# A change to a kernel

A Trainium2 kernel in raw Bass. Each change is traced through the code before it is run; then its result is given, and at the end why.

## The inputs

From the reference program:

~~~python
kernel_name = 'mk_adaln_d1_jaxref_r4_ee8f5a'
_drawn_inputs = setup_inputs
def setup_inputs(seed: int=0):
    np.random.seed(seed)
    _w = jnp.asarray
    def _L0_attn_setup():
        import jax, jax.numpy as jnp
        import numpy as np
        DIM = 256
        HEADS = 16
        HEAD_DIM = DIM // HEADS
        SCALE = float(HEAD_DIM ** (-0.25))
        ROPE_BASE = 10000.0
        def apply_rope(x):
            B, N, H, D = x.shape
            half = D // 2
            inv_freq = 1.0 / ROPE_BASE ** (jnp.arange(half, dtype=jnp.float32) / half)
            freqs = jnp.arange(N, dtype=jnp.float32)[:, None] * inv_freq[None, :]
            cos = jnp.cos(freqs)[None, :, None, :].astype(x.dtype)
            sin = jnp.sin(freqs)[None, :, None, :].astype(x.dtype)
            x1, x2 = (x[..., :half], x[..., half:])
            return jnp.concatenate([x1 * cos - x2 * sin, x1 * sin + x2 * cos], axis=-1)
        key = jax.random.key(seed)
        k1, k2, k3 = jax.random.split(key, 3)
        x = jax.random.normal(k1, (4, 1024, DIM), dtype=jnp.float32)
        w_qkv = jax.random.normal(k2, (DIM, 3 * DIM), dtype=jnp.float32) * 0.02
        w_out = jax.random.normal(k3, (DIM, DIM), dtype=jnp.float32) * 0.02
        return {'x': x, 'w_qkv': w_qkv, 'w_out': w_out}
    _L0_attn_in = _L0_attn_setup()
    def _L0_ffn_setup():
        import jax, jax.numpy as jnp
        import numpy as np
        B, S, D, H, E = (2, 512, 256, 1024, 8)
        key = jax.random.key(seed)
        k0, k1, k2, k3 = jax.random.split(key, 4)
        x = jax.random.normal(k0, (B, S, D), dtype=jnp.float32)
        router_w = jax.random.normal(k1, (E, D), dtype=jnp.float32) * 0.02
        w1 = jax.random.normal(k2, (E, D, H), dtype=jnp.float32) * 0.02
        w2 = jax.random.normal(k3, (E, H, D), dtype=jnp.float32) * 0.02
        return {'x': x, 'router_w': router_w, 'w1': w1, 'w2': w2}
    _L0_ffn_in = _L0_ffn_setup()
    _L0_c = _w((lambda *s: np.random.randn(*s).astype(np.float32) * 0.05)(8, 256))
    _L0_wmod = _w((lambda *s: np.random.randn(*s).astype(np.float32) * 0.05)(256, 6 * 256) * 256 ** (-0.5))
    _d = {'L0_attn_x': _L0_attn_in['x'], 'L0_attn_w_qkv': _L0_attn_in['w_qkv'], 'L0_attn_w_out': _L0_attn_in['w_out'], 'L0_ffn_router_w': _L0_ffn_in['router_w'], 'L0_ffn_w1': _L0_ffn_in['w1'], 'L0_ffn_w2': _L0_ffn_in['w2'], 'L0_c': _L0_c, 'L0_wmod': _L0_wmod}
    _x0 = _d['L0_attn_x']
    _d['L0_attn_x'] = jax.random.normal(jax.random.fold_in(jax.random.key(seed), 1), (8, 512, 256), dtype=_x0.dtype)
    del _x0
    return _d
def setup_inputs(seed=0):
    import zlib
    import numpy as np
    out = dict(_drawn_inputs(seed))
    spreads = {}
    factors = {'L0_attn_w_qkv': 8.0,
     'L0_attn_w_out': 8.0,
     'L0_ffn_router_w': 3.299,
     'L0_ffn_w1': 2.946,
     'L0_ffn_w2': 2.867,
     'L0_c': 2.839,
     'L0_wmod': 2.832}
    for name, (base, spread) in spreads.items():
        noise = np.random.default_rng([zlib.crc32(name.encode()), seed]).standard_normal(out[name].shape)
        drawn = base * np.exp(spread * noise) if base else spread * noise
        out[name] = jnp.asarray(drawn.astype(out[name].dtype))
    for name, factor in factors.items():
        out[name] = (out[name] * factor).astype(out[name].dtype)
    return out
~~~

## The kernel

This version passes the check below. Parts that the changes do not touch are left out, as marked.

~~~python
from contextlib import ExitStack
import numpy as np
import concourse.bass as bass
from concourse import mybir
ALU = mybir.AluOpType
ACT = mybir.ActivationFunctionType
AX_X = mybir.AxisListType.X
F32 = mybir.dt.float32
F16 = mybir.dt.float16
I32 = mybir.dt.int32
U32 = mybir.dt.uint32
P = 128
B, S, D = 8, 512, 256
NH, HD = 16, 16
E, H = 8, 1024
KT = D // P
MT = H // P
CPB = S // P
NC = B * CPB
T = B * S
VW = HD + 1
HG = 8
EW = KT * H
PIECE = 2 * EW // CPB
CUT = PIECE // 2
MAXB = (2 * T + E * (P - 1)) // P
UC = 8
TB = -(-MAXB // UC) * UC
# ... lines 29 to 32 left out
WS = 64.0
Q_SCALE = float(HD ** -0.25)
# ... lines 35 to 37 left out
ORDER_DVE = (("t1", 4), ("stats", 0), ("mv", 0), ("den", 3), ("xc", 0), ("at", 3), ("h", 0), ("sloq", 1),
             ("m1", 2), ("stl", 1), ("stats2", 4), ("mv2", 4), ("xc2", 4), ("wlo2", 1), ("rope", 0),
             ("kTs", 1), ("vlo", 0), ("h2", 4), ("wlo", 0), ("m0", 1), ("f", 0))
ORDER_POOL = (("x1", 4), ("rs", 0), ("slok", 1), ("hlo", 0), ("ml0", 2), ("alo", 3), ("rs2", 4), ("R", 0),
              ("ml1", 2), ("h2lo", 4))
ORDER_ACT = (("shi", 1), ("mh0", 2), ("ahi", 3), ("hhi", 0), ("h2Te", 5), ("sth", 1), ("hTe", 0), ("qTs", 1),
# ... lines 44 to 50 stand in the diff
        self.n = self.b * unroll + self.c
        self.p = self.c % 2
        self.pairs = self.b * (unroll // 2) + self.c // 2
    def slot(self, count):
        return self.c % count, self.b * (self.unroll // count) + self.c // count
    def back(self, k):
        return At(self.b, self.c - k, self.unroll)
    def inside(self, count):
        return not isinstance(self.n, int) or 0 <= self.n < count
def wait(eng, sem, value, most=None):
    if isinstance(value, int):
        if most is not None:
            value = min(value, most)
        if value <= 0:
            return
    eng.wait_ge(sem, value)
def adaln_block(nc, x, w_qkv, w_out, router_w, w1, w2, c_in, wmod, rope_cos, rope_sin, out):
    ctx = ExitStack()
    with ctx:
        def sb(name, shape, dt=F32):
# ... lines 71 to 82 stand in the diff
        before = sb("before", [P, P], F16)
        ones = sb("ones", [P, P], F16)
        consts = sb("consts", [P, 2])
        eps, minus_half = consts[:, 0:1], consts[:, 1:2]
        cos_t = sb("cos_t", [P, CPB, HD // 2])
        sin_t = sb("sin_t", [P, CPB, 2, HD // 2])
        wqhi = sb("wqhi", [P, KT, 3 * D], F16)
        wqlo = sb("wqlo", [P, KT, 3 * D], F16)
        wohi = sb("wohi", [P, KT, D], F16)
        wolo = sb("wolo", [P, KT, D], F16)
        rwhi = sb("rwhi", [P, KT, E], F16)
        rwlo = sb("rwlo", [P, KT, E], F16)
# ... lines 95 to 97 left out
        logits = sb("logits", [P, E, NC])
        xt = sb("xt", [P, 2 * CPB * D])
# ... lines 100 to 103 left out
        h16 = sb("h16", [P, 2, D], F16)
        hT = sb("hT", [P, 2, D], F16)
        ra = sb("ra", [P, 2 * D])
        rb = sb("rb", [P, 2 * D])
        h = rb[:, 0:D]
        feat = sb("feat", [P, 2 * D])
        v16 = sb("v16", [P, CPB, 2, NH, VW], F16)
        qst = sb("qst", [P, NH, 4, HD], F16)
        kst = sb("kst", [P, NH, 4, HD], F16)
        qstT = sb("qstT", [P, 8 * P], F16)
        kstT = sb("kstT", [P, 8 * P], F16)
        am = sb("am", [P, 2, 2, 4 * P])
        amhi = sb("amhi", [P, 2, 2, 4 * P], F16)
        amlo = sb("amlo", [P, 2, 2, 4 * P], F16)
        state = sb("state", [P, 2, 2, NH * VW], F16)
        den = sb("den", [P, 2, NH])
        attn = ra[:, 0:D]
        a16 = sb("a16", [P, 2, D], F16)
        aT = sb("aT", [P, 2, D], F16)
        x1 = sb("x1", [P, 2, D])
        h2 = sb("h2", [P, D])
        h2_16 = sb("h2_16", [P, 2, 2, D], F16)
        h2T = sb("h2T", [P, 2, D], F16)
# ... lines 127 to 129 left out
        small = feat[:, 0:14 * NC].rearrange("p (k i) -> p k i", k=14)
        slot_i = ra[:, 0:4 * NC].bitcast(I32).rearrange("p (u k i) -> p u k i", u=2, k=2)
        slot_f = ra[:, 4 * NC:8 * NC].rearrange("p (u k i) -> p u k i", u=2, k=2)
        w_q = wqlo[:, :, :].rearrange("p k n -> p (k n)").bitcast(F32)
        block_e, gidx, sidx, cwT = (w_q[:, i * TB:(i + 1) * TB] for i in range(4))
        block_e, gidx, sidx = (t.bitcast(I32) for t in (block_e, gidx, sidx))
        gi = sb("gi", [P, GB], U32)
# ... lines 137 to 143 stand in the diff
        x16 = qstT[:, :].rearrange("p (q n) -> p q n", q=2)
        yw = x1
        b_place = am[:, :, :, :].rearrange("p g o n -> p (g o n)")[:, 0:2 * 4 * P].rearrange(
            "p (w k i t) -> p w k i t", w=2, k=2, i=2)
        b_block = amhi[:, :, :, :].rearrange("p g o n -> p (g o n)").bitcast(F32)[:, 0:2 * 4 * TB].rearrange(
            "p (w k i j) -> p w k i j", w=2, k=2, i=2)
# ... lines 150 to 172 stand in the diff
                            " state sth stl ear sc0 m0 mh0 ml0 sc1 m1 mh1 ml1 pv0 pv1 den rec at ahi alo aT aTe pj"
                            " t1 x1 st2 mv2 ve2 rs2 xc2 h2 h2hi h2lo h2T h2Te lg lge whi wlo wlo2")
        s_x = [sem(f"s_x{c}") for c in range(CPB)]
        s_moda = sem("s_moda")
# ... lines 177 to 183 left out
        s_pool = sem("s_pool")
        s_dve = sem("s_dve")
        s_pe = sem("s_pe")
        s_act = sem("s_act")
# ... lines 188 to 194 stand in the diff
        out_rows = out.rearrange("b s d -> (b s) d")
        w1_v = w1.rearrange("e (k p) h -> p e k h", p=P)
        w2_v = w2.rearrange("e (m p) d -> p e m d", p=P)
        MOD = {k: i * D for i, k in enumerate(("sa", "ca", "ga", "sb", "cb", "gb"))}
        def x_slot(a):
            return xt[:, bass.ds((a.b % 2) * (CPB * D) + a.c * D, D)]
        def own(t, u):
            return t.rearrange("p (j u w) -> p j u w", u=2, w=VW)[64 * u:64 * u + 64, :, u, :]
        def steps_of(order, works):
            def step(a):
                for name, back in order:
                    m = a.back(back)
                    if m.inside(NC):
                        works[name](m)
            return step
        def steps_a(eng, step, after_first=None):
            for c in range(2 * CPB):
                step(At(0, c, CPB))
                if c == 0 and after_first:
                    after_first()
            with eng.Fori(2, B - 1) as b:
                for c in range(CPB):
                    step(At(b, c, CPB))
            for c in range(CPB + LAG_A):
                step(At(B - 1, c, CPB))
        def steps_b(eng, step):
            for c in range(2):
                step(At(0, c, 2))
            with eng.Fori(1, NC // 4 - 1) as b:
                for c in range(2):
                    step(At(b, c, 2))
            for c in range(2):
                step(At(NC // 4 - 1, c, 2))
        def steps_c(eng, step):
            for c in range(UC):
                step(At(0, c, UC))
            with eng.Fori(1, MAXB // UC) as b:
                for c in range(UC):
                    step(At(b, c, UC))
            for c in range(MAXB % UC + LAG_C):
                step(At(MAXB // UC, c, UC))
        class Chain:
            def __init__(self, eng, sem_):
                self.eng, self.sem, self.n = eng, sem_, 0
            def __call__(self, ins):
                self.n += 1
# ... lines 241 to 248 stand in the diff
            eng.sem_inc(s_carry, 1)
        POOL_CONST = 16
        ACT_EXP, ACT_W, ACT_EXP2 = 1, 4, 5
        MOD_BANK = (1, 5, 6)
        PE_T, PE_MOD_A, PE_MOD, PE_RANK, PE_TABLE = 1, 2, 3, 4, 5
        @block.vector
        def _(dve):
# ... lines 256 to 258 left out
            link(v.tensor_scalar(c_exp, c_exp, 1.0, None, ALU.add))
            link(v.reciprocal(c_exp, c_exp))
            link(v.tensor_tensor(c_silu, c_raw, c_exp, ALU.mult))
            marks["silu"] = link.n
            dve.wait_ge(s_pe, PE_T)
            link(v.tensor_copy(cT, bank[0][:, 0:KT * B].rearrange("p (k b) -> p k b", k=KT)))
            rw_ps = bank[0][:, KT * B:KT * (B + E)].rearrange("p (k e) -> p k e", k=KT)
            link(v.tensor_scalar(rwhi[:, :, :], rw_ps, WS, None, ALU.mult))
            link(v.scalar_tensor_tensor(out=rwlo[:, :, :], in0=rw_ps, scalar=WS, in1=rwhi[:, :, :],
                                        op0=ALU.mult, op1=ALU.subtract))
            marks["t"] = link.n
            def modulation(rows):
                for k, add in rows:
                    o = MOD[k]
                    src = bank[MOD_BANK[o // 512]][0:B, o % 512:o % 512 + D]
                    dst = mod_s[o // (4 * D)][:, o % (4 * D):o % (4 * D) + D]
                    if add is None:
                        link(v.tensor_scalar(gate_s, src, 0.0, 2.0, ALU.is_ge, ALU.mult))
                        link(v.tensor_copy(gate_a, src))
                        link(v.scalar_tensor_tensor(out=gate_a, in0=gate_a, scalar=-1.0, in1=gate_a,
                                                    op0=ALU.mult, op1=ALU.max))
                        link(v.tensor_scalar(gate_a, gate_a, GATE_MIN, None, ALU.max))
# ... lines 281 to 293 left out
            def stats(src, k, done):
                v.bn_stats(st[:, k, :], src).then_inc(a_[done], 1)
            def mean_var(m, k, ready, free, done):
                wait(dve, a_[ready], m.n + 1)
                wait(dve, a_[free], m.n)
                carry(dve)
                v.bn_aggr(mv[:, k, :], st[:, k, :]).then_inc(a_[done], 1)
            def centred(src, k, dst, rows, done):
                v.scalar_tensor_tensor(out=dst, in0=src, scalar=mv[:, k, 0:1], in1=rows[:, D:2 * D],
                                       op0=ALU.subtract, op1=ALU.mult).then_inc(a_[done], 1)
            def modulated(m, k, dst, rows, centre, ready, done):
                wait(dve, a_[centre], m.n + 1)
                wait(dve, a_[ready], m.n + 1)
                v.scalar_tensor_tensor(out=dst, in0=dst, scalar=rstd[:, k:k + 1], in1=rows[:, 0:D],
                                       op0=ALU.mult, op1=ALU.add).then_inc(a_[done], 1)
            def low(dst, src, high, done):
                v.tensor_tensor(dst, src, high, ALU.subtract).then_inc(a_[done], 1)
# ... lines 311 to 332 left out
            def rope(m):
# ... lines 334 to 342 left out
                for o in range(2):
                    last = v.tensor_tensor(rbv[:, :, o, :], qk[:, :, 1 - o, :],
                                           sin_t[:, m.c, o:o + 1, :].broadcast_to([P, 2 * NH, half_d]), ALU.mult)
                last.then_inc(a_["rope"], 1)
            def features(m):
                wait(dve, a_["exp"], m.n + 1)
                v.scalar_tensor_tensor(out=feat[:, :], in0=feat[:, :], scalar=1.0, in1=rb[:, :],
                                       op0=ALU.min, op1=ALU.add).then_inc(a_["f"], 1)
# ... lines 351 to 354 left out
            def k_copy(m):
                wait(dve, a_["Tk"], m.n + 1)
                wait(dve, a_["sc1"], m.n)
                v.tensor_copy(kstT[:, :], bank[6][:, :].bitcast(F16)).then_inc(a_["kTs"], 1)
            def mask(m, g):
                wait(dve, a_[f"sc{g}"], m.n + 1)
                wait(dve, a_[f"ml{g}"], m.n)
                for odd in range(2):
                    last = v.tensor_tensor(am[:, g, odd, :].rearrange("p (h t) -> p h t", t=P),
# ... lines 364 to 366 left out
                last.then_inc(a_[f"m{g}"], 1)
# ... lines 368 to 378 left out
            def quotient(m):
# ... lines 380 to 384 left out
                v.tensor_tensor(attn[:, :].rearrange("p (h d) -> p h d", d=HD), sums[:, :, 0:HD],
                                den[:, 1, :].rearrange("p (h u) -> p h u", u=1).broadcast_to([P, NH, HD]),
                                ALU.mult).then_inc(a_["at"], 1)
            def gated(m):
# ... lines 389 to 391 left out
                v.scalar_tensor_tensor(out=x1[:, m.p, :], in0=bank[2][:, 0:D], scalar=1.0 / WS,
                                       in1=mod_g[:, :], op0=ALU.mult, op1=ALU.mult).then_inc(a_["t1"], 1)
# ... lines 394 to 396 left out
            def second_centre(m):
                wait(dve, a_["mv2"], m.n + 1)
                wait(dve, a_["h2lo"], m.n)
                if m.c == 0:
# ... lines 401 to 410 stand in the diff
                "stats": first_stats, "mv": lambda m: mean_var(m, 0, "st", "h", "mv"), "xc": first_centre,
                "h": first_modulated, "vlo": v_low, "rope": rope, "f": features, "sloq": q_low, "kTs": k_copy,
                "m0": lambda m: mask(m, 0), "m1": lambda m: mask(m, 1), "stl": state_low,
# ... lines 414 to 416 left out
                "wlo": lambda m: weights_low(m, 0, "wlo"), "wlo2": lambda m: weights_low(m, 1, "wlo2")}))
            ec = [E, NC]
            def tile(k):
                return stage[:, :, :].rearrange("p q n -> p (q n)")[:, 256 * k:256 * (k + 1)]
            def full(k):
                return tile(k).rearrange("p (e i) -> p e i", e=E)
# ... lines 423 to 432 left out
            start, cnt, nblk, nblk_c, base = (small[:, k, 0:E] for k in range(9, 14))
# ... lines 434 to 441 left out
            link(v.tensor_reduce(rs, over_e(prob), AX_X, ALU.add))
# ... lines 443 to 496 left out
            for c in range(UC - 2, -1, -1):
                link(v.scalar_tensor_tensor(out=digits, in0=digits, scalar=float(E), in1=eight[:, :, c],
                                            op0=ALU.mult, op1=ALU.add))
            G = TB // UC
            link(v.tensor_copy(block_e[:, 0:G], digits))
            link(v.tensor_copy(block_e[:, G:2 * G - 1], eight[:, 0:-1, UC - 1]))
            link(v.tensor_scalar(block_e[:, G:2 * G - 1], block_e[:, G:2 * G - 1], 3 * UC, None,
# ... lines 504 to 506 left out
            def two_chunks(a):
                def slots_of(u, n):
                    return slot_f[:, u, :, bass.ds(2 * a.n, 2)].rearrange("p k (i u) -> p k i u", u=1)\
# ... lines 510 to 522 left out
            link(v.tensor_copy(cwT[:, :], table[:, 1, :]))
            link(v.tensor_scalar(tok, table[:, 0, :], -1.0, None, ALU.add))
            link(v.tensor_scalar(pad, table[:, 0, :], 0.0, float(NOWHERE + 1), ALU.is_equal, ALU.mult))
            link(v.tensor_scalar(gidx[:, :], tok, 0.0, None, ALU.max))
            link(v.tensor_tensor(sidx[:, :], tok, pad, ALU.add))
            def load_gi(m):
# ... lines 529 to 535 stand in the diff
            def step_c(a):
                m = a.back(2)
                if m.inside(MAXB):
# ... lines 539 to 549 stand in the diff
                if m.inside(MAXB):
                    wait(dve, c_["xT"], m.n + 1)
# ... lines 552 to 557 stand in the diff
                        h_ = slice(g * 512, g * 512 + 512)
                        v.tensor_tensor(glo[:, a.p, h_], g32[:, a.p, h_], ghi[:, a.p, h_], ALU.subtract)\
                            .then_inc(c_[done], 1)
            steps_c(dve, step_c)
        @block.gpsimd
        def _(pool):
# ... lines 564 to 568 left out
            link(g.memset(ident[:, :], 0.0))
# ... lines 570 to 574 left out
            for t in (ident, ident16):
# ... lines 576 to 580 left out
            link(g.iota(iota_i[:, :], pattern=[[1, P]], base=0, channel_multiplier=0))
            link(g.tensor_copy(iota_f[:, :], iota_i[:, :]))
            assert link.n == POOL_CONST, link.n
            link(g.iota(tile_i[:, :], pattern=[[P, NC]], base=0, channel_multiplier=0))
            link(g.tensor_copy(tile_f[:, :], tile_i[:, :]))
            link(g.iota(tile_i[:, :], pattern=[[P, NC]], base=1, channel_multiplier=1))
            link(g.tensor_copy(id1[:, :], tile_i[:, :]))
            link(g.iota(iota_i[:, 0:E], pattern=[[-1, E]], base=E, channel_multiplier=0))
            link(g.tensor_copy(rev[:, :], iota_i[:, 0:E]))
            def root(k, ready, mid, done, count):
                wait(pool, ready, count)
                g.tensor_tensor(var[:, k:k + 1], mv[:, k, 1:2], eps[:, :], ALU.add).then_inc(mid, 1)
                wait(pool, mid, count)
                g.tensor_tensor(rstd[:, k:k + 1], var[:, k:k + 1], minus_half[:, :], ALU.pow)\
                    .then_inc(done, 1)
# ... lines 596 to 606 left out
            def low(dst, src, high, done):
                g.tensor_tensor(dst, src, high, ALU.subtract).then_inc(a_[done], 1)
# ... lines 609 to 612 left out
            def h_low(m):
# ... lines 614 to 619 left out
            def k_low(m):
                wait(pool, a_["shi"], m.n + 1)
                f = feat[:, D:2 * D].rearrange("p (h u d) -> p h u d", h=NH, u=1)
                low(kst[:, :, 2:4, :], f.broadcast_to([P, NH, 2, HD]), kst[:, :, 0:2, :], "slok")
            def residual(m):
                wait(pool, a_["t1"], m.n + 1)
                g.tensor_tensor(x1[:, m.p, :], x1[:, m.p, :], x_slot(m), ALU.add).then_inc(a_["x1"], 1)
            def rotated(m):
                wait(pool, a_["rope"], m.n + 1)
                g.tensor_tensor(ra[:, :], ra[:, :], rb[:, :], ALU.add).then_inc(a_["R"], 1)
            steps_a(pool, steps_of(ORDER_POOL, {
                "rs": first_root, "hlo": h_low, "slok": k_low, "R": rotated, "ml0": lambda m: scores_low(m, 0),
# ... lines 632 to 634 left out
            def two_chunks(a):
                i = bass.ds(2 * a.n, 2)
                wait(pool, b_["block"], a.n + 1)
                wait(pool, b_["mm"], a.n - 1)
                for q, val in enumerate((id1[:, i].rearrange("p (k i) -> p k i", k=1).broadcast_to([P, 2, 2]),
                                         small[:, 5:7, i])):
                    last = g.tensor_tensor(b_rhs[:, a.p, :, :, q, :], b_block[:, a.p, :, :, :],
                                           val.rearrange("p k (i u) -> p k i u", u=1).broadcast_to([P, 2, 2, TB]),
                                           ALU.mult)
                last.then_inc(b_["rhs"], 1)
            steps_b(pool, two_chunks)
            pool.wait_ge(s_row[0], 16 * (NC // 2))
            pool.wait_ge(s_row[1], 16 * (NC // 2))
            pool.wait_ge(s_gb, 16)
            pool.wait_ge(s_out[0], 16 * (NC // 2))
# ... lines 650 to 663 stand in the diff
                    wait(pool, s_sc, 16 * m.n)
                    carry(pool)
# ... lines 666 to 674 stand in the diff
        def _(act):
            v = nc.scalar
            def copy(out_, in_, scale=1.0):
                return v.activation(out_, in_, ACT.Copy, scale=scale)
            act.wait_ge(s_ld["c"], 16)
            v.activation(c_exp, c_raw, ACT.Exp, scale=-1.0).then_inc(s_act, 1)
            act.wait_ge(s_ld["wq"], 16 * KT)
            for k in range(KT):
                copy(wqhi[:, k, :], wq_raw[k], WS).then_inc(s_act, 1)
            act.wait_ge(s_ld["wo"], 16)
            copy(wohi[:, :, :], wo_raw, WS).then_inc(s_act, 1)
            act.wait_ge(s_pool, POOL_CONST)
            def parts(t):
                return t.bitcast(F16).rearrange("p (q n) -> p q n", q=2)
            def earlier_done(m):
                prev = m.back(1)
                if prev.inside(NC) and prev.c > 0:
                    wait(act, a_["ear"], (CPB - 1) * prev.b + prev.c)
            def h_high(m):
                wait(act, a_["h"], m.n + 1)
                wait(act, a_["hT"], m.n)
                copy(h16[:, 0, :], h[:, :]).then_inc(a_["hhi"], 1)
            def h_copy(m):
                wait(act, a_["hT"], m.n + 1)
                wait(act, a_["v"], m.n)
                copy(hT[:, :, :], parts(bank[0][:, 0:D])).then_inc(a_["hTe"], 1)
            def v_high(m):
                wait(act, a_["v"], m.n + 1)
                wait(act, a_["pv1"], m.n - CPB + 1)
                copy(v16[:, m.c, 0, :, 0:HD], bank[2][:, 0:D].rearrange("p (h d) -> p h d", d=HD), 1.0 / WS)\
                    .then_inc(a_["vhi"], 1)
            def relu_exp(m):
# ... lines 707 to 710 left out
                v.activation(feat[:, :], ra[:, :], ACT.Exp).then_inc(a_["exp"], 1)
            def stack_high(m):
# ... lines 713 to 719 left out
                copy(kst[:, :, 0:2, :], f[:, 1].broadcast_to([P, NH, 2, HD])).then_inc(a_["shi"], 1)
            def q_copy(m):
# ... lines 722 to 724 left out
                copy(qstT[:, :], bank[3][:, :].bitcast(F16)).then_inc(a_["qTs"], 1)
            def scores_high(m, g):
                wait(act, a_[f"m{g}"], m.n + 1)
                wait(act, a_[f"pv{g}"], m.n)
                copy(amhi[:, g, :, :], am[:, g, :, :]).then_inc(a_[f"mh{g}"], 1)
            def state_high(m):
# ... lines 731 to 734 left out
                copy(own(state[:, m.p, 0, :], 0), own(bank[4][:, 0:NH * VW], 0))
                copy(own(state[:, m.p, 0, :], 1), own(bank[4][:, 0:NH * VW], 1)).then_inc(a_["sth"], 1)
            def attention_high(m):
                wait(act, a_["at"], m.n + 1)
                wait(act, a_["aT"], m.n)
                copy(a16[:, 0, :], attn[:, :]).then_inc(a_["ahi"], 1)
            def attention_copy(m):
                wait(act, a_["aT"], m.n + 1)
                wait(act, a_["pj"], m.n)
                copy(aT[:, :, :], parts(bank[0][:, 0:D])).then_inc(a_["aTe"], 1)
            def h2_high(m):
# ... lines 746 to 748 left out
                copy(h2_16[:, m.p, 0, :], h2[:, :]).then_inc(a_["h2hi"], 1)
            def h2_copy(m):
                wait(act, a_["h2T"], m.n + 1)
                wait(act, a_["lg"], m.n)
                copy(h2T[:, :, :], parts(bank[0][:, 0:D])).then_inc(a_["h2Te"], 1)
            def logits_out(m):
                wait(act, a_["lg"], m.n + 1)
                copy(logits[:, :, bass.ds(m.n, 1)], bank[0][:, 0:E].rearrange("p (e u) -> p e u", u=1), 1.0 / WS)\
# ... lines 757 to 764 stand in the diff
                "ahi": attention_high, "aTe": attention_copy, "h2hi": h2_high, "h2Te": h2_copy,
                "lge": logits_out, "whi": weights_high}))
            act.wait_ge(s_dve, marks["shift"])
# ... lines 768 to 782 stand in the diff
            t = nc.tensor
            def mm3(dst, xhi_, xlo_, whi, wlo, start=True, stop=True):
                t.matmul(dst, xhi_, whi, start=start, stop=False)
                t.matmul(dst, xhi_, wlo, start=False, stop=False)
                return t.matmul(dst, xlo_, whi, start=False, stop=stop)
# ... lines 788 to 790 left out
            for i, src in enumerate((c_silu, rw_raw)):
                for k in range(KT):
                    o = (i * KT + k) * B
                    last = t.transpose(bank[0][:, o:o + B], src[:, k * P:(k + 1) * P], ident[0:B, 0:B])
            last.then_inc(s_pe, 1)
            pe.wait_ge(s_dve, marks["t"])
            pe.wait_ge(s_ld["wmod"], 16 * KT * 3)
            for j in range(3):
                for k in range(KT):
                    last = t.matmul(bank[MOD_BANK[j]][0:B, :], cT[:, k, :], wmod_raw[k][j],
                                    start=(k == 0), stop=(k == KT - 1))
                if j != 1:
                    last.then_inc(s_pe, 1)
            pe.wait_ge(s_dve, marks["wo"])
            def scores(m, g):
# ... lines 806 to 811 left out
                for h_ in range(HG * g, HG * g + HG):
                    j, odd = h_ // 2, h_ % 2
                    rows = slice(64 * odd, 64 * odd + 64)
                    cols = slice(j * P, j * P + P)
                    o = (j % 4) * P
                    last = t.matmul(bank[5 + odd][:, o:o + P], kstT[rows, cols], qstT[rows, cols],
                                    start=True, stop=True)
                last.then_inc(a_[f"sc{g}"], 1)
            def earlier(m):
# ... lines 821 to 824 left out
                for j in range(NH // 2):
                    two = slice(2 * j * VW, (2 * j + 2) * VW)
                    for i in range(2):
                        last = t.matmul(bank[7][:, two], qstT[:, j * P:(j + 1) * P], state[:, 1 - m.p, i, two],
                                        start=(j == i == 0), stop=False, skip_group_check=True)
                last.then_inc(a_["ear"], 1)
            def attend(m, g):
# ... lines 832 to 834 left out
                for h_ in range(HG * g, HG * g + HG):
                    o = bank[7][:, h_ * VW:(h_ + 1) * VW]
                    q = slice(h_ // 2 % 4 * P, (h_ // 2 % 4 + 1) * P)
                    hi, lo = amhi[:, g, h_ % 2, q], amlo[:, g, h_ % 2, q]
# ... lines 839 to 841 left out
                    last = t.matmul(o, lo, vhi, start=False, stop=True, skip_group_check=True)
                last.then_inc(a_[f"pv{g}"], 1)
            def transpose_parts(dst, src, n=2 * KT):
                for j in range(n):
                    last = t.transpose(dst[:, :].bitcast(F16)[:, j * P:(j + 1) * P], src[:, j * P:(j + 1) * P],
                                       ident16[:, :])
                return last
# ... lines 849 to 852 left out
            def product(dst, xT_, whi, wlo, n):
                for k in range(KT):
                    c_k = slice(k * P, (k + 1) * P)
                    last = mm3(dst, xT_[:, 0, c_k], xT_[:, 1, c_k], whi[:, k, n], wlo[:, k, n],
# ... lines 857 to 868 left out
            def v_product(m):
                bank_free(m, ("t1", -4), ("vlo", -1))
                product(bank[2][:, 0:D], hT, wqhi, wqlo, slice(2 * D, 3 * D)).then_inc(a_["v"], 1)
            def qk_product(m):
                wait(pe, a_["hTe"], m.n + 1)
                wait(pe, a_["rope"], m.n)
                product(bank[1][:, :], hT, wqhi, wqlo, slice(0, 2 * D)).then_inc(a_["qk"], 1)
# ... lines 876 to 883 left out
            def state_product(m):
# ... lines 885 to 889 left out
                for j in range(NH // 2):
# ... lines 891 to 893 left out
                    for i in range(2):
                        last = t.matmul(o, k_, v16[:, m.c, i, two, :].rearrange("p h w -> p (h w)"),
                                        start=(m.c == j == i == 0), stop=(i == 1), skip_group_check=True)
                last.then_inc(a_["state"], 1)
# ... lines 898 to 901 left out
            def projection(m):
                wait(pe, a_["aTe"], m.n + 1)
                bank_free(m, ("vlo", 3), ("t1", -1))
                product(bank[2][:, 0:D], aT, wohi, wolo, slice(0, D)).then_inc(a_["pj"], 1)
# ... lines 906 to 909 left out
            def router(m):
                wait(pe, a_["h2Te"], m.n + 1)
                bank_free(m, ("aTe", 2))
                product(bank[0][:, 0:E], h2T, rwhi, rwlo, slice(0, E)).then_inc(a_["lg"], 1)
# ... lines 914 to 918 left out
            flat = stage[:, :, :].rearrange("p q n -> p (q n)")
            sel = flat[:, 5 * 256:5 * 256 + 128].bitcast(F16)
            pe.wait_ge(s_dve, marks["sel"])
            t.matmul(bank[1][:, 0:E * NC], before[:, :], sel, start=True, stop=True)
            t.matmul(bank[2][:, 0:E * NC], ones[:, :], sel, start=True, stop=True).then_inc(s_pe, 1)
            def two_chunks(a):
                wait(pe, b_["place"], a.n + 1)
                wait(pe, b_["rhs"], a.n + 1)
                for j in range(4):
                    k, i = j // 2, j % 2
                    last = t.matmul(bank[7][:, 0:2 * TB], b_place[:, a.p, k, i, :],
# ... lines 930 to 932 left out
                last.then_inc(b_["mm"], 1)
            steps_b(pe, two_chunks)
            pe.wait_ge(b_["mm"], NC // 2)
            pe.sem_inc(s_pe, 1)
            def xT(m):
# ... lines 938 to 944 stand in the diff
            xT(At(0, 0, UC))
            expert = {}
            def step_c(a):
                if a.c == 0 and a.inside(MAXB):
                    digits = pe.value_load(block_e[0:1, bass.ds(a.b, 1)], min_val=0, max_val=E ** (UC + 1) - 1)
                    for c in (*range(UC), -1):
                        expert[c] = digits % E
                        digits = digits // E
                if a.back(-1).inside(MAXB):
                    xT(a.back(-1))
                if a.inside(MAXB):
                    e = expert[a.c]
                    wait(pe, c_["xTe"], a.n + 1)
# ... lines 958 to 989 stand in the diff
            def load_x(a):
                wait(sp, a_["h"], a.n - CPB + 1)
                carry(sp)
                sp.dma_start(x_slot(a), x_rows[bass.ds(a.n * P, P), :]).then_inc(s_x[a.c], 16)
            def load_mod(dst, b, lo, done):
                sp.dma_start(dst[:, :], mod_d[bass.ds(b, 1), lo * D:lo * D + dst.shape[1]].broadcast_to(
                    [P, dst.shape[1]])).then_inc(done, 16)
            def load_piece(a):
                wait(sp, a_["wlo2"], a.n - 1)
                if a.c < KT:
                    src = w1_v[:, bass.ds(a.b, 1), a.c, :].rearrange("p e h -> p (e h)")
                    dst = stage[:, a.p, :]
                else:
                    q = MT // 2
                    src = w2_v[:, bass.ds(a.b, 1), (a.c - KT) * q:(a.c - KT + 1) * q, :].rearrange(
                        "p e m d -> p (e m) d")
                    dst = stage[:, a.p, :].rearrange("p (m d) -> p m d", m=q)
                carry(sp)
                sp.dma_start(dst, src).then_inc(s_w[a.p], 16)
            sp.dma_start(c_raw, c_in).then_inc(s_ld["c"], 16)
            for k in range(KT):
                for j in range(3):
                    sp.dma_start(wmod_raw[k][j], wmod[k * P:(k + 1) * P, 512 * j:512 * j + 512])\
                        .then_inc(s_ld["wmod"], 16)
            sp.dma_start(rw_raw, router_w).then_inc(s_ld["rw"], 16)
            load_x(At(0, 0, CPB))
            load_x(At(0, 1, CPB))
            for k in range(KT):
                sp.dma_start(wq_raw[k], w_qkv[k * P:(k + 1) * P, :]).then_inc(s_ld["wq"], 16)
            sp.dma_start(cos_t[:, :, :], rope_cos).then_inc(s_ld["cos"], 16)
            sp.dma_start(sin_t[:, :, :, :], rope_sin).then_inc(s_ld["sin"], 16)
            sp.dma_start(wo_raw, w_out.rearrange("(k p) n -> p k n", p=P)).then_inc(s_ld["wo"], 16)
            sp.wait_ge(s_dve, marks["mod_a"])
            sp.dma_start(mod_d[:, 0:2 * D], mod_s[0][:, 0:2 * D]).then_inc(s_ms, 16)
# ... lines 1024 to 1026 left out
            def rest_of_modulation():
                sp.wait_ge(s_dve, marks["mod"])
                sp.dma_start(mod_d[:, 2 * D:4 * D], mod_s[0][:, 2 * D:4 * D]).then_inc(s_ms, 16)
                sp.dma_start(mod_d[:, 4 * D:6 * D], mod_s[1]).then_inc(s_ms, 16)
# ... lines 1031 to 1033 left out
                sp.dma_start(rows_d.rearrange("(b s) n -> b s n", b=B)[:, :, D:2 * D],
                             mod_d[:, MOD["gb"]:MOD["gb"] + D].rearrange("b (u d) -> b u d", u=1)
                             .broadcast_to([B, S, D])).then_inc(s_gb, 16)
            def step(a):
# ... lines 1038 to 1041 left out
                if m.inside(NC):
                    wait(sp, a_["x1"], m.n + 1)
                    carry(sp)
                    sp.dma_start(out_rows[bass.ds(m.n * P, P), :], x1[:, m.p, :]).then_inc(s_out[m.p], 16)
# ... lines 1046 to 1066 left out
def rope_tables():
# ... lines 1068 to 1070 left out
    scale = np.float32(Q_SCALE / WS)
# ... lines 1072 to 1075 left out
def kernel(**inputs):
# ... lines 1077 to 1081 left out
    args = [nc.dram_tensor(name, a.shape, mybir.dt.from_np(a.dtype), kind="ExternalInput").ap()
            for name, a in arrays.items()]
    args.append(nc.dram_tensor("out_dram", (B, S, D), F32, kind="ExternalOutput").ap())
# ... lines 1085 to 1087 left out
~~~

## The check

Each version is built for the chip and then run in the instruction-level simulator with its race detector on. The run must end, and the outputs must be finite and agree with the reference within bounds. A version can fail by a data race, a semaphore race, a deadlock, NaN or inf, wrong values, a read of memory that it has not written, or a refusal by the build. The simulator fills memory that was never written with NaN and refuses most reads of bytes that still belong to an earlier tile.

## Change 1, to the kernel above

~~~diff
--- before.py
+++ after.py
@@ -44,7 +44,8 @@
              ("mh1", 2), ("whi", 0), ("vhi", 0), ("aTe", 3), ("exp", 0), ("h2hi", 4), ("lge", 5))
 LAG_C = 2
 NOWHERE = 2 * T
-GB = 4
+GB = 8
+AHEAD = 5
 class At:
     def __init__(self, b, c, unroll):
         self.unroll, self.b, self.c = unroll, b + c // unroll, c % unroll
@@ -71,12 +72,15 @@
             return ctx.enter_context(nc.sbuf_tensor(name, shape, dt))
         def sem(name):
             return ctx.enter_context(nc.semaphore(name))
-        bank = [ctx.enter_context(nc.psum_tensor(f"bank{i}", [P, 512], F32)) for i in range(8)]
+        bank = [ctx.enter_context(nc.psum_tensor(f"bank{i}", [P, 512], F32)) for i in range(3)]
+        hidden = [ctx.enter_context(nc.psum_tensor(f"hidden{g}", [P, 2, 512], F32)) for g in range(2)]
+        bank += [hidden[g][:, i, :] for g in range(2) for i in range(2)]
+        bank.append(ctx.enter_context(nc.psum_tensor("bank7", [P, 512], F32)))
         mod_d = nc.dram_tensor("mod_rows", (B, 6 * D), F32, kind="Internal").ap()
         rows_d = nc.dram_tensor("ffn_rows", (T, 2 * D), F32, kind="Internal").ap()
         w1s = [[[sb(f"w1{part}_k{k}_{g}", [P, E * CUT], F16) for g in range(2)] for k in range(KT)]
                for part in ("hi", "lo")]
-        w2s = [[sb(f"w2{part}_{j}", [P, E * CUT], F16) for j in range(MT // 2)] for part in ("hi", "lo")]
+        w2s = [sb(f"w2_{j}", [P, E * 2 * CUT], F16) for j in range(MT // 2)]
         stage = sb("stage", [P, 2, PIECE])
         ident16 = sb("ident16", [P, P], F16)
         causal = sb("causal", [P, P])
@@ -137,7 +141,10 @@
         si = sb("si", [P, GB], U32)
         def halves(t):
             return t.rearrange("p (q n) -> p q n", q=2)
-        xg = xt[:, :].rearrange("p (q n) -> p q n", q=GB)
+        xg = [t[:, q * 2 * D:(q + 1) * 2 * D] for t in (xt, stage[:, :, :].rearrange("p q n -> p (q n)"))
+              for q in range(GB // 2)]
+        h_low = (feat[:, :], rb[:, :])
+        y_low, y_sum = ra[:, 0:D], ra[:, D:2 * D]
         g32 = am[:, :, :, :].rearrange("p g o n -> p g (o n)")
         ghi = halves(amhi[:, :, :, :].rearrange("p g o n -> p (g o n)"))
         glo = halves(amlo[:, :, :, :].rearrange("p g o n -> p (g o n)"))
@@ -150,23 +157,23 @@
         b_rhs = xt[:, 0:2 * 8 * TB].rearrange("p (w k i q j) -> p w k i q j", w=2, k=2, i=2, q=2)
         w_ones = rb[:, 0:E * NC]
         rev = sb("rev", [P, E])
-        def late(t):
-            return t[:, E // 2 * CUT:E * CUT].bitcast(F32)
-        wmod_raw = [[late(w2s[0][(k * 3 + j) // 2])[:, (k * 3 + j) % 2 * 512:(k * 3 + j) % 2 * 512 + 512]
-                     for j in range(3)] for k in range(KT)]
-        wq_raw = [late(t)[:, 0:3 * D] for t in (w2s[0][3], w2s[1][0])]
-        wo_raw = late(w2s[1][1])[:, 0:KT * D].rearrange("p (k n) -> p k n", k=KT)
-        rw_raw = late(w2s[1][1])[0:E, 512:512 + D]
-        c_raw = late(w2s[1][1])[0:B, 768:768 + D]
-        c_exp = late(w2s[1][2])[0:B, 0:D]
-        c_silu = late(w2s[1][2])[0:B, D:2 * D]
-        cT = late(w2s[1][2])[:, 512:512 + KT * B].rearrange("p (k b) -> p k b", k=KT)
-        ident = late(w2s[1][2])[:, 640:640 + P]
-        iota_i = late(w2s[1][2])[:, 768:768 + P].bitcast(I32)
-        tile_i = late(w2s[1][2])[:, 896:896 + NC].bitcast(I32)
-        mod_s = (late(w2s[1][3])[0:B, 0:4 * D], late(w1s[1][0][0])[0:B, 0:2 * D])
-        gate_s = late(w1s[1][0][0])[0:B, 512:512 + D]
-        gate_a = late(w1s[1][0][0])[0:B, 768:768 + D]
+        def late(t, lo, n, rows=P):
+            half = t.shape[1] // 2
+            return t[:, half:2 * half].bitcast(F32)[0:rows, lo:lo + n]
+        wmod_raw = [[late(w2s[(k * 3 + j) // 4], (k * 3 + j) % 4 * 512, 512) for j in range(3)] for k in range(KT)]
+        wq_raw = [late(w2s[1], 1024, 3 * D), late(w2s[2], 0, 3 * D)]
+        wo_raw = late(w2s[2], 768, KT * D).rearrange("p (k n) -> p k n", k=KT)
+        rw_raw = late(w2s[2], 1280, D, E)
+        c_raw = late(w2s[2], 1536, D, B)
+        c_exp = late(w2s[2], 1792, D, B)
+        c_silu = late(w2s[1], 1792, D, B)
+        mod_s = (late(w2s[3], 0, 4 * D, B), late(w1s[1][0][0], 0, 2 * D, B))
+        ident = late(w2s[3], 1024, P)
+        iota_i = late(w2s[3], 1152, P).bitcast(I32)
+        tile_i = late(w2s[3], 1280, NC).bitcast(I32)
+        cT = late(w2s[3], 1312, KT * B).rearrange("p (k b) -> p k b", k=KT)
+        gate_s = late(w1s[1][0][0], 512, D, B)
+        gate_a = late(w1s[1][0][0], 768, D, B)
         def counters(prefix, names):
             return {k: sem(prefix + k) for k in names.split()}
         a_ = counters("a_", "st mv ve rs xc h hhi hlo hT hTe v vhi vlo qk rope R exp f shi sloq slok Tq qTs Tk kTs"
@@ -188,7 +195,7 @@
         s_ms = sem("s_ms")
         b_ = counters("b_", "block place rhs mm")
         s_carry = sem("s_carry")
-        c_ = counters("c_", "gi xT xTe hA hB gA gB glA glB y yw")
+        c_ = counters("c_", "gi xT xTe hA hB lA lB sA sB gA gB glA glB y yl yw")
         s_g = [sem(f"s_g{q}") for q in range(GB)]
         s_sc = sem("s_sc")
         x_rows = x.rearrange("b s d -> (b s) d")
@@ -241,8 +248,16 @@
                 ins.then_inc(self.sem, 1)
                 self.eng.wait_ge(self.sem, self.n)
         def piece(a, part, half):
-            t = w1s[part][a.c][half] if a.c < KT else w2s[part][2 * (a.c - KT) + half]
-            return t[:, bass.ds(a.b * CUT, CUT)]
+            if a.c < KT:
+                return w1s[part][a.c][half][:, bass.ds(a.b * CUT, CUT)].rearrange("p (m n) -> p m n", m=2)
+            return w2s[2 * (a.c - KT) + half][:, bass.ds(a.b * 2 * CUT, 2 * CUT)].rearrange(
+                "p (m q n) -> p m q n", m=2, q=2)[:, :, part, :]
+        def staged(a, half):
+            return stage[:, a.p, half * CUT:(half + 1) * CUT].rearrange("p (m n) -> p m n", m=2)
+        def quarters(g):
+            return hidden[g][:, :, :].rearrange("p i (m q n) -> p (i m) q n", m=2, q=2)
+        def four(t):
+            return t.rearrange("p (m n) -> p m n", m=4)
         block = ctx.enter_context(nc.Block())
         marks = {}
         def carry(eng):
@@ -401,10 +416,9 @@
                     wait(dve, s_modb, 16 * (m.b + 1))
                 centred(x1[:, m.p, :], 1, h2[:, :], mod_b, "xc2")
             def weights_low(m, half, done):
-                cols = slice(half * PIECE // 2, (half + 1) * PIECE // 2)
                 wait(dve, a_["whi"], m.n + 1)
                 carry(dve)
-                v.scalar_tensor_tensor(out=piece(m, 1, half), in0=stage[:, m.p, cols], scalar=WS,
+                v.scalar_tensor_tensor(out=piece(m, 1, half), in0=staged(m, half), scalar=WS,
                                        in1=piece(m, 0, half), op0=ALU.mult, op1=ALU.subtract)\
                     .then_inc(a_[done], 1)
             steps_a(dve, steps_of(ORDER_DVE, {
@@ -529,7 +543,7 @@
                 q, used = m.slot(GB)
                 wait(dve, s_g[q], 16 * used)
                 v.tensor_copy(gi[:, q:q + 1], gidx[:, bass.ds(m.n, 1)]).then_inc(c_["gi"], 1)
-            for c in range(3):
+            for c in range(AHEAD):
                 load_gi(At(0, c, UC))
             dve.wait_ge(c_["xT"], 1)
             v.tensor_copy(x16[:, 0, :], bank[0][:, 0:D].bitcast(F16)).then_inc(c_["xTe"], 1)
@@ -539,11 +553,12 @@
                     wait(dve, s_sc, 16 * (m.n - 1))
                     q = m.c % GB
                     v.tensor_copy(si[:, q:q + 1], sidx[:, bass.ds(m.n, 1)])
-                    wait(dve, c_["y"], m.n + 1)
-                    v.scalar_tensor_tensor(out=yw[:, m.p, :], in0=bank[1 + m.p][:, 0:D],
-                                           scalar=cwT[:, bass.ds(m.n, 1)], in1=xg[:, q, D:2 * D],
-                                           op0=ALU.mult, op1=ALU.mult).then_inc(c_["yw"], 1)
-                m = a.back(-3)
+                    wait(dve, c_["yl"], m.n + 1)
+                    v.tensor_tensor(y_sum, bank[1 + m.p][:, 0:D], y_low, ALU.add)
+                    v.scalar_tensor_tensor(out=yw[:, m.p, :], in0=y_sum, scalar=cwT[:, bass.ds(m.n, 1)],
+                                           in1=xg[q][:, D:2 * D], op0=ALU.mult, op1=ALU.mult)\
+                        .then_inc(c_["yw"], 1)
+                m = a.back(-AHEAD)
                 if m.inside(MAXB):
                     load_gi(m)
                 m = a.back(-1)
@@ -552,6 +567,11 @@
                     wait(dve, c_["hB"], m.n - 1)
                     v.tensor_copy(x16[:, m.p, :], bank[7 * m.p][:, 0:D].bitcast(F16)).then_inc(c_["xTe"], 1)
                 if a.inside(MAXB):
+                    for g, ready, done in ((0, "lA", "sA"), (1, "lB", "sB")):
+                        wait(dve, c_[ready], a.n + 1)
+                        dst = g32[:, a.p, g * 512:g * 512 + 512]
+                        v.tensor_tensor(four(dst), quarters(g)[:, :, 0, :], four(h_low[g]), ALU.add)\
+                            .then_inc(c_[done], 1)
                     for g, ready, done in ((0, "gA", "glA"), (1, "gB", "glB")):
                         wait(dve, c_[ready], a.n + 1)
                         wait(dve, c_["y"], a.n - 1)
@@ -650,14 +670,17 @@
             pool.wait_ge(s_out[1], 16 * (NC // 2))
             def gather(m):
                 wait(pool, c_["gi"], m.n + 1)
-                wait(pool, c_["yw"], m.n - 3)
+                wait(pool, c_["yw"], m.n - GB + 1)
                 carry(pool)
                 q = m.c % GB
-                g.indirect_dma_start(xg[:, q, :], None, rows_d,
+                g.indirect_dma_start(xg[q], None, rows_d,
                                      bass.IndirectOffsetOnAxis(ap=gi[:, q:q + 1], axis=0)).then_inc(s_g[q], 16)
-            gather(At(0, 0, UC))
-            gather(At(0, 1, UC))
+            for c in range(AHEAD):
+                gather(At(0, c, UC))
             def step_c(a):
+                m = a.back(-AHEAD)
+                if m.inside(MAXB):
+                    gather(m)
                 m = a.back(2)
                 if m.inside(MAXB):
                     wait(pool, c_["yw"], m.n + 1)
@@ -666,9 +689,6 @@
                     g.indirect_dma_start(out_rows, bass.IndirectOffsetOnAxis(ap=si[:, m.c % GB:m.c % GB + 1], axis=0),
                                          yw[:, m.p, :], None, bounds_check=T - 1, oob_is_err=False,
                                          compute_op=ALU.add).then_inc(s_sc, 16)
-                m = a.back(-2)
-                if m.inside(MAXB):
-                    gather(m)
             steps_c(pool, step_c)
             pool.wait_ge(s_sc, 16 * MAXB)
         @block.scalar
@@ -757,8 +777,8 @@
                     .then_inc(a_["lge"], 1)
             def weights_high(m):
                 wait(act, s_w[m.p], 16 * (m.pairs + 1))
-                copy(piece(m, 0, 0), stage[:, m.p, 0:CUT], WS)
-                copy(piece(m, 0, 1), stage[:, m.p, CUT:PIECE], WS).then_inc(a_["whi"], 1)
+                copy(piece(m, 0, 0), staged(m, 0), WS)
+                copy(piece(m, 0, 1), staged(m, 1), WS).then_inc(a_["whi"], 1)
             steps_a(act, steps_of(ORDER_ACT, {
                 "hhi": h_high, "hTe": h_copy, "vhi": v_high, "exp": relu_exp, "shi": stack_high, "qTs": q_copy,
                 "mh0": lambda m: scores_high(m, 0), "mh1": lambda m: scores_high(m, 1), "sth": state_high,
@@ -768,15 +788,23 @@
             flat = stage[:, :, :].rearrange("p q n -> p (q n)")
             v.activation(flat[:, 0:256], flat[:, 256:512], ACT.Exp).then_inc(s_act, 1)
             def step_c(a):
+                m = a.back(2)
+                if m.inside(MAXB):
+                    wait(act, c_["y"], m.n + 1)
+                    wait(act, c_["yw"], m.n)
+                    copy(y_low, bank[1 + m.p][:, D:2 * D]).then_inc(c_["yl"], 1)
                 if a.inside(MAXB):
-                    for g, ready, done, freed in ((0, "hA", "gA", "glA"), (1, "hB", "gB", "glB")):
-                        src = bank[3 + 2 * a.p + g][:, :]
+                    for g, ready, freed, done in ((0, "hA", "sA", "lA"), (1, "hB", "sB", "lB")):
+                        wait(act, c_[ready], a.n + 1)
+                        wait(act, c_[freed], a.n)
+                        copy(four(h_low[g]), quarters(g)[:, :, 1, :]).then_inc(c_[done], 1)
+                    for g, ready, done in ((0, "sA", "gA"), (1, "sB", "gB")):
                         h_ = slice(g * 512, g * 512 + 512)
                         wait(act, c_[ready], a.n + 1)
-                        wait(act, c_[freed], a.n - 1)
-                        v.activation(g32[:, a.p, h_], src, ACT.Gelu, scale=1.0 / WS)
                         wait(act, c_["y"], a.n - 1)
-                        v.activation(ghi[:, a.p, h_], src, ACT.Gelu, scale=1.0 / WS).then_inc(c_[done], 1)
+                        v.activation(ghi[:, a.p, h_], g32[:, a.p, h_], ACT.Gelu, scale=1.0 / WS)
+                        v.activation(g32[:, a.p, h_], g32[:, a.p, h_], ACT.Gelu, scale=1.0 / WS)\
+                            .then_inc(c_[done], 1)
             steps_c(act, step_c)
         @block.tensor
         def _(pe):
@@ -938,7 +966,7 @@
                 q, used = m.slot(GB)
                 wait(pe, s_g[q], 16 * (used + 1))
                 wait(pe, c_["xTe"], m.n - 1)
-                transpose_parts(bank[7 * m.p], xg[:, q, 0:D].bitcast(F16)).then_inc(c_["xT"], 1)
+                transpose_parts(bank[7 * m.p], xg[q][:, 0:D].bitcast(F16)).then_inc(c_["xT"], 1)
             pe.wait_ge(s_dve, marks["block_e"])
             pe.wait_ge(a_["whi"], NC)
             pe.wait_ge(a_["wlo2"], NC)
@@ -958,32 +986,32 @@
                     for mt in range(MT):
                         g, q = mt // 4, mt % 4
                         if q == 0:
-                            wait(pe, c_["gA" if g == 0 else "gB"], a.n - 1)
-                        dst = bank[3 + 2 * a.p + g][:, q * P:(q + 1) * P]
+                            wait(pe, c_["sA" if g == 0 else "sB"], a.n)
+                        dst = hidden[g][:, q // 2, q % 2 * 2 * P:(q % 2 + 1) * 2 * P]
                         for k in range(KT):
                             w_ = bass.ds(e * CUT + q * P, P)
-                            c_k = slice(k * P, (k + 1) * P)
-                            last = mm3w(dst, w1s[0][k][g][:, w_], w1s[1][k][g][:, w_], x16[:, a.p, c_k], x16[:, a.p, D:2 * D][:, c_k],
-                                        start=(k == 0), stop=(k == KT - 1))
+                            both = x16[:, a.p, :].rearrange("p (q n) -> p q n", q=2)[:, :, k * P:(k + 1) * P]
+                            t.matmul(dst.rearrange("p (q n) -> p q n", q=2), w1s[0][k][g][:, w_], both,
+                                     start=(k == 0), stop=False)
+                            last = t.matmul(dst[:, P:2 * P], w1s[1][k][g][:, w_], both[:, 0, :],
+                                            start=False, stop=(k == KT - 1))
                         if q == 3:
                             last.then_inc(c_["hA" if g == 0 else "hB"], 1)
                 m = a.back(1)
                 if m.inside(MAXB):
                     e = expert[a.c - 1]
+                    y = bank[1 + m.p]
                     wait(pe, c_["yw"], m.n - 1)
                     for mt in range(MT):
                         if mt % 4 == 0:
                             wait(pe, c_["glA" if mt == 0 else "glB"], m.n + 1)
-                        w_ = bass.ds(e * CUT + mt % 2 * D, D)
+                        w_ = e * 2 * CUT + mt % 2 * 2 * D
                         c_m = slice(mt * P, (mt + 1) * P)
-                        last = mm3(bank[1 + m.p][:, 0:D], ghi[:, m.p, c_m], glo[:, m.p, c_m],
-                                   w2s[0][mt // 2][:, w_], w2s[1][mt // 2][:, w_],
-                                   start=(mt == 0), stop=(mt == MT - 1))
+                        t.matmul(y[:, :], ghi[:, m.p, c_m], w2s[mt // 2][:, bass.ds(w_, 2 * D)],
+                                 start=(mt == 0), stop=False)
+                        last = t.matmul(y[:, D:2 * D], glo[:, m.p, c_m], w2s[mt // 2][:, bass.ds(w_, D)],
+                                        start=False, stop=(mt == MT - 1))
                     last.then_inc(c_["y"], 1)
-            def mm3w(dst, whi, wlo, xhi_, xlo_, start, stop):
-                t.matmul(dst, whi, xhi_, start=start, stop=False)
-                t.matmul(dst, whi, xlo_, start=False, stop=False)
-                return t.matmul(dst, wlo, xhi_, start=False, stop=stop)
             steps_c(pe, step_c)
         @block.sync
         def _(sp):
~~~

### Trace

1. The hunks, in order.
- `GB` goes from 4 to 8 and `AHEAD = 5` is new.
- PSUM: `bank[3..6]` become slices of `hidden[0]` and `hidden[1]`, two banks each.
- `w2s` becomes four F16 tensors that hold both parts.
- `xg` becomes eight slots over `xt` and `stage`. `h_low` aliases `feat` and `rb`; `y_low` and `y_sum` alias `ra`.
- `late` and the startup buffers move.
- Semaphores `lA lB sA sB yl` are new.
- `piece`, `staged`, `quarters` and `four` set views.
- DVE: `weights_low`, `load_gi`, a sum before `yw`, and sums into `g32`.
- Pool: gathers run five ahead. ACT: `weights_high`, copies of low halves, Gelu from `g32`. PE: wider products.

2. Startup space. `CUT` = 512, so a `w2s` tensor has 8192 F16 and its late half is 2048 fp32 words. `w2s[0]` holds four wmod blocks. `w2s[1]` holds two blocks to 1024, `wq_raw[0]` to 1792 and `c_silu` to 2048. `w2s[2]` has cuts at 768, 1280, 1536, 1792 and 2048. `w2s[3]` holds `mod_s[0]` to 1024, `ident` to 1152, `iota_i` to 1280, `tile_i` to 1312 and `cT` to 1328. Nothing overlaps. Total weight bytes are unchanged.

3. Are these bytes overwritten too early? An expert's piece starts at `a.b * 1024`, so the late half is first touched at b = 4. ACT now writes the high part over `mod_s[0]`. By then `h` and `h2` have been produced from rows reloaded from `mod_d`, and ACT waits on `h` in `h_high`. The upload of `mod_s` precedes those rows. Closed, as far as the printed lines show.

4. Weight layout. One w2 expert is [m0 hi, m0 lo, m1 hi, m1 lo], 256 each. PE reads from `e * 2 * CUT + mt % 2 * 2 * D`: for mt = 5, e = 3 that is 3072 + 512 in `w2s[2]`, hi then lo. The first matmul gives ghi·hi in columns 0:256 and ghi·lo in 256:512; the second adds glo·hi to the latter. Their sum is the old three-term product.

5. Hidden products. `both` takes hi and lo of x16 at k·128. For q = 3 the output is `hidden[g][:, 1, 256:512]`. Half 0 gets w_hi·x_hi; half 1 gets w_hi·x_lo and then w_lo·x_hi. One output is 256 words inside one bank. The start at k = 0 clears bits for its bank only after the neighbouring group has finished adding, and the Trainium skill's PSUM page says bits, not data, are cleared. The last matmul writes only half 1 of the group; the printed lines do not show how the check treats that.

6. Can PE overwrite hidden sums in use? For chunk n, g = 0, PE waits `sA >= n`. ACT copies after `hA >= n+1` and increments `lA`; DVE adds after `lA >= n+1` and increments `sA`. The chain also separates the engines on banks 3 and 4, and likewise on 5 and 6. `h_low[g]` is rewritten only after `wait(act, c_[freed], a.n)`. At n = 0 the waits vanish; at n = 9 they ask for 9. Closed.

7. Activations. ACT reads `g32` after `sA`, writes `ghi`, then rewrites `g32` in place; `gA` comes at the end. DVE computes `glo` after `gA`. Before overwriting slot n % 2, ACT waits `y >= n-1`, so chunk n-2 has been consumed. DVE rewrites `g32` for n after its own earlier reads and after `gB` of n-2. This holds.

8. Gathers. Slots 4..7 lie in `stage`. The first needs `gi >= 5`, which DVE gives only after table work, and after `stage`'s earlier readers have been joined. Gather m waits `yw >= m-7`, so m-8 is finished. At step 10, gather 15 waits for 8 while the scatter at that step waits for yw 9. `load_gi(15)` waits for gather 7, already issued. No cycle appears: PE reaches y(a-1) after hidden(a), and ACT and DVE use y(a-2).

9. Output. ACT copies `bank[1 + m.p][:, D:2 * D]` into `y_low` after `y >= m.n+1` and `yw >= m.n`, then increments `yl`. DVE waits `yl >= m.n+1`, so the two do not meet on the bank.

10. DVE then runs `v.tensor_tensor(y_sum, bank[1 + m.p][:, 0:D], y_low, ALU.add)` with no increment. The next instruction is `v.scalar_tensor_tensor(out=yw[:, m.p, :], in0=y_sum, ...)`. Does anything order the write of `y_sum` before this read? No `wait` stands between them, no semaphore is raised by the first, and `c_["yw"]` is raised only by the second. No other Vector instruction lies between. `ra[:, D:2*D]` is the same 256 words in both.

11. Does queue order cover it? The Trainium skill's VectorE page says the drain does not make a same-engine read after write safe, and that a tail of the previous op's output was read stale. The kernel's own lines agree: `modulated` waits on `a_[centre]`, a DVE counter, before rereading `dst`; `second_centre` waits on `mv2`; `Chain` waits after each instruction. The new pair has no such wait, so the access is unordered at m = 0 and at every later chunk.

12. The other new same-engine neighbours are likely harmless: the two Gelu calls read the same part of `g32` and the second rewrites it in place; the two `weights_high` copies write separate tensors.

13. Weighing. Layout, values, slots and handshakes hold on the printed lines. The unordered write and read of `y_sum` is present on every schedule, and a race detector should report it at the first chunk of the last phase. An objection to groups whose last matmul writes only half 1 is only a possibility. The forecast is a data race.

Verdict before the run: it fails with a data race (chance of passing: 8 in 100).

### Result

The version failed with a data race.

~~~text
RaceCondition: Single-core race (core 0)
READ(ra) without proper synchronization with prior op WRITE(ra) which is DVE instruction #986, but this READ is only synchronized with DVE instructions through #982.
Prior Instruction I-1552 : DVE TensorTensor wait:S[c_yl]>=1 out=[dt.float32@ra_set+256:[[512, 128], [1, 256]]] in=[dt.float32@bank1_set:[[512, 128], [1, 256]], dt.float32@ra_set:[[512, 128], [1, 256]]] op=AluOpType.add 
Current Instruction I-1553 : DVE TensorScalarPtr out=[dt.float32@x1_set:[[512, 128], [1, 256]]] in=[dt.float32@ra_set+256:[[512, 128], [1, 256]], dt.float32@wqlo_set+216:[[768, 128], [1, 1]], dt.float32@xt_set+256:[[2048, 128], [1, 256]]] op0=AluOpType.mult reverse0=False op1=AluOpType.mult reverse1=False apply_transpose=False is_tensor_scalar_addr=False is_scalar_tensor_tensor=True is_tensor_tensor_scan=False negate_second_output=False  update:S[c_yw]++1
~~~

## Trying a fix

Steps 10 and 11 found this fault. I-1552 is the sum that writes `y_sum`, the message's `ra_set+256`, as DVE instruction #986; I-1553 reads those words while ordered with DVE only through #982. This repair counts the sum's completion and waits for that count before the product.

~~~diff
--- before.py
+++ after.py
@@ -196,5 +196,5 @@
         b_ = counters("b_", "block place rhs mm")
         s_carry = sem("s_carry")
-        c_ = counters("c_", "gi xT xTe hA hB lA lB sA sB gA gB glA glB y yl yw")
+        c_ = counters("c_", "gi xT xTe hA hB lA lB sA sB gA gB glA glB y yl ys yw")
         s_g = [sem(f"s_g{q}") for q in range(GB)]
         s_sc = sem("s_sc")
@@ -555,5 +555,6 @@
                     v.tensor_copy(si[:, q:q + 1], sidx[:, bass.ds(m.n, 1)])
                     wait(dve, c_["yl"], m.n + 1)
-                    v.tensor_tensor(y_sum, bank[1 + m.p][:, 0:D], y_low, ALU.add)
+                    v.tensor_tensor(y_sum, bank[1 + m.p][:, 0:D], y_low, ALU.add).then_inc(c_["ys"], 1)
+                    wait(dve, c_["ys"], m.n + 1)
                     v.scalar_tensor_tensor(out=yw[:, m.p, :], in0=y_sum, scalar=cwT[:, bass.ds(m.n, 1)],
                                            in1=xg[q][:, D:2 * D], op0=ALU.mult, op1=ALU.mult)\
~~~

Each chunk raises `ys` once, and the product waits for `m.n + 1`, so every read of `y_sum` follows its write. The next sum waits for `yl`, which ACT raises only after waiting for the previous `yw`, so reuse is ordered too. The wait follows its own increment and adds no cycle. One semaphore is added, likely within the limit. The remaining risk is a fault in later chunks, in the loop or in the values, that this early stop hid. Chance of passing: 82 in 100.

The patched version passed the check.

The run confirms that the count on the sum and the wait before the product remove the race, and that no hidden fault stops the check. The patched version was not run on a chip. The patch cures the fault and keeps the whole change. The printed lines show no second place to mend.

## Why change 1 failed

The rule comes from the race message and from the Trainium skill's VectorE page: program order on that engine does not make a read after a write safe. Before the change there was no temporary. One Vector instruction read the PSUM bank directly after waiting for `y`, which PE raises.

A chip could be harmed: that page reports a `tensor_copy` of the tail of the tile just written reading about 32 stale bf16 columns when nothing intervenes. This exact fp32 pair was not run on a chip.

The trace in hindsight. Steps 10 and 11 decided it. One detail elsewhere is false as a general statement. Step 3 says "An expert's piece starts at `a.b * 1024`"; that holds for `w2s`, while a `w1s` piece starts at `a.b * CUT`, which is `a.b * 512`. Its conclusion, b = 4, is right for both. The patched version settles step 5's doubt about groups whose last matmul writes only half 1, since those lines are unchanged and it built and passed. Step 3 rested on left-out lines for the reloads of the modulation rows.

To carry over. When a change splits one Vector instruction into two joined by a temporary, check that a wait before the second covers the completion of the first, even where they are adjacent on one queue. The count may be raised by the first itself, as here, or by something ordered after its completion.
